# A change to a kernel

A Trainium2 kernel in raw Bass for eight cores. Each change is traced through the code before it is run; then its result is given, and at the end why.

## The inputs

From the reference program:

~~~python
kernel_name = 'mk_macaron_d2_jaxref_r4_1ac6cd'
~~~

The reference program's inputs, by name, type and shape, before any split over the cores:

~~~text
L0_attn_x: float32 [2, 2048, 256]
L0_attn_norm1_w: float32 [256]
L0_attn_norm2_w: float32 [256]
L0_attn_in_proj_w: float32 [1280, 256]
L0_attn_out_proj_w: float32 [256, 256]
L0_attn_fc_w: float32 [1024, 256]
L0_attn_proj_w: float32 [256, 1024]
L0_ffn_gamma: float32 [256]
L0_ffn_beta: float32 [256]
L0_ffn_w_q: float32 [2048, 256]
L0_ffn_keys: float32 [8, 64, 2, 128]
L0_ffn_key_in: float32 [4096, 256]
L0_ffn_key_out: float32 [4096, 256]
L1_attn_wq: float32 [16, 256, 16]
L1_attn_bq: float32 [16, 1, 16]
L1_attn_wk: float32 [16, 256, 16]
L1_attn_bk: float32 [16, 1, 16]
L1_attn_wv: float32 [16, 256, 16]
L1_attn_bv: float32 [16, 1, 16]
L1_attn_wo: float32 [256, 256]
L1_attn_bo: float32 [256]
L1_ffn_gate_W: float32 [256, 8]
L1_ffn_gate_b: float32 [8]
L1_ffn_expert_W: float32 [8, 256, 256]
L1_ffn_expert_b: float32 [8, 256]
~~~

## The kernel

This version passes the check below. Parts that the changes do not touch are left out, as marked.

~~~python
from contextlib import ExitStack
import numpy as np
import concourse.bass as bass
from concourse import mybir
F32 = mybir.dt.float32
F16 = mybir.dt.float16
BF16 = mybir.dt.bfloat16
U32 = mybir.dt.uint32
U16 = mybir.dt.uint16
ALU = mybir.AluOpType
ACT = mybir.ActivationFunctionType
AX_X = mybir.AxisListType.X
P = 128
D = 256
DH = D // P
LN_EPS = 1e-5
def wait_count(eng, sem, count):
    if count > 0:
        eng.wait_ge(sem, count)
# ... lines 20 to 34 left out
    def sb(self, name, shape, dt=F32):
        return self.stack.enter_context(self.nc.sbuf_tensor(f"{self.name}_{name}", shape, dt))
    def ps(self, name, shape, dt=F32):
        return self.stack.enter_context(self.nc.psum_tensor(f"{self.name}_{name}", shape, dt))
    def sem(self, name):
        self.sems.append(self.nc.alloc_semaphore(name=f"{self.name}_{name}"))
        return self.sems[-1]
# ... lines 42 to 53 left out
def row_statistics(c, st, NT, mean, rstd, var_eps=None, x=None, x_in=None):
# ... lines 55 to 61 left out
    def statistics(dve):
# ... lines 63 to 76 left out
        dve.scalar_tensor_tensor(out=w[1][:], in0=w[3][:], scalar=0.25, in1=w[2][:],
                                 op0=ALU.mult, op1=ALU.add).then_inc(var_ready, 1)
# ... lines 79 to 97 left out
def peer_ffn(nc, name, x, st, ident, ident16, NALL, NT, w, yT_dram, keys_dram, x_in=None):
    gamma, beta, w_q, keysT, key_inT, key_out = w
    H, K, NK, KD = 8, 8, 64, 128
    NE = NK * NK
    NJ = NE // P
    JG = 4
    NG = NJ // JG
    HK = H * K
    S = 2 * H * NK
    HM = P // 4
    NB = 4
    MQ = P // 2 // NB
    WS = 4096.0
    KS = 64.0
    PS = 16.0
    RING = 4
    LAG = 3
    LEAD = 4
    with Chip(nc, name) as c:
# ... lines 117 to 134 left out
        with Chip(nc, name + "a") as a:
# ... lines 136 to 139 left out
            RY = 4
# ... lines 141 to 185 left out
            with nc.Block() as block:
# ... lines 187 to 222 left out
                def _(dve):
                    statistics(dve)
                    def y_pair(i, k):
                        wait_count(dve, transposed, i - RY + 1)
                        for a in range(2):
                            t = 2 * i + a
                            ins = dve.tensor_scalar(y[:, i % RY, a, :], tile_of(x, t), mean[:, one(t)], rstd[:, one(t)],
                                                    ALU.subtract, ALU.mult)
                        ins.then_inc(y_ready, 1)
                    def stats_pair(i, k):
                        dve.wait_ge(yT_ready, i + 1)
                        for h in range(DH):
                            st = bst[:, h, i, :]
                            ins = dve.bn_stats(st, yT[:, i % RY, h, :, :].rearrange("p a n -> p (a n)"))
                        ins.then_inc(stats_done, 1)
# ... lines 238 to 250 left out
                    dve.tensor_scalar(rv[:], mv[:, :, 1], 1e-5, None, ALU.add).then_inc(var_ready, 1)
# ... lines 252 to 263 left out
                    dve.tensor_copy(xbias_wide[:], xbias[:].unsqueeze(2).broadcast_to([P, DH, P])).then_inc(affine_ready, 1)
# ... lines 265 to 307 left out
                def _(act):
# ... lines 309 to 324 left out
                    for n, pairs in enumerate(FOLDS):
                        pairs_of(act, FOLDS[n - 1] if n else 2, pairs, yT_pair)
                        act.wait_ge(folded, n + 1)
                        act.activation(wc[:, n // 2, (n % 2) * 512:(n % 2 + 1) * 512], psW[:, n % 2, :],
                                       ACT.Copy).then_inc(fold_copied, 1)
# ... lines 330 to 336 left out
                    for n in range(2):
                        act.wait_ge(shift_done, n + 1)
                        act.activation(shift_high[:, n * 512:(n + 1) * 512], psW[:, n, :], ACT.Copy, scale=KS)
                        act.activation(shift_wide[:, n * 512:(n + 1) * 512], psW[:, n, :], ACT.Copy, scale=KS
                                       ).then_inc(shift_copied, 1)
        with Chip(nc, name + "b") as b:
            sim = b.sb("sim", [P, S])
            top = b.sb("top", [P, 2 * H, K])
            topi = b.sb("topi", [P, 2 * H, K], U32)
            topf = b.sb("topf", [P, K, 2 * H], F16)
            pairs = b.sb("pairs", [P, H * K * K])
            pair = pairs[:].rearrange("p (h a b) -> p h a b", h=H, a=K)
            hot = pairs[:].bitcast(F16).rearrange("p (k n) -> p k n", k=K)
            best = b.sb("best", [P, K, H])
            pick = b.sb("pick", [P, K, H], U16)
            rank = b.sb("rank", [P, 2, HK], U16)
            ixy = b.sb("ixy", [P, 2, HK], F16)
            upper = b.sb("upper", [P, HK], F16)
            expo = b.sb("expo", [P, K, H])
            ex = b.sb("ex", [P, K, H])
            total = b.sb("total", [P, H])
            inv = b.sb("inv", [P, H])
            wt = b.sb("wt", [P, HK])
# ... lines 360 to 366 stand in the diff
            left = b.sb("left", [P, 2, HM, P], F16)
            right = b.sb("right", [P, 2, 2, HM, NJ], F16)
            A = b.sb("A", [P, 2, NJ, P])
            G = b.sb("G", [P, RING, JG * P])
            GP = b.sb("GP", [P, RING, 2, JG * P], F16)
            neg_ident = b.sb("neg_ident", [P, P], F16)
            BANKS = 3
            psO = b.ps("psO", [P, BANKS, 512])
# ... lines 375 to 377 left out
            psI = psS[:].bitcast(F16)
            sims_done, sim_copied, sim_used = (
                b.sem(n) for n in ("sims_done", "sim_copied", "sim_used"))
            expo_ready, ex_ready, cat_ready, cat_turned, catT_ready = (
                b.sem(n) for n in ("expo_ready", "ex_ready", "cat_ready", "cat_turned", "catT_ready"))
            factors_ready, built, A_ready = b.sem("factors_ready"), b.sem("built"), b.sem("A_ready")
# ... lines 384 to 389 stand in the diff
            out_high, out_low = b.sem("out_high"), b.sem("out_low")
            SPLITS = {(-LEAD, NG - 1): 4, (1 - LEAD, 0): 2, (1 - LEAD, 1): 2, (1 - LEAD, 2): 2,
                      (2 - LEAD, 0): 3, (2 - LEAD, 1): 3}
            assert sum(SPLITS.values()) == PIECES and JG * P == PIECE
            def splits(t, g):
                first = sum(n for at, n in SPLITS.items() if at < (t, g))
                return range(first, first + SPLITS.get((t, g), 0) if SPLIT_KEYS else first)
            def run(eng, step):
                for t in range(-LEAD, NT):
                    step(t, t // 2)
            def has(t):
# ... lines 401 to 406 stand in the diff
                @block.gpsimd
                def _(pool):
                    pool.iota(iota8[:], [[1, K], [0, 2 * HK]], base=0, channel_multiplier=0)
                    pool.iota(iota128[:], [[1, P]], base=0, channel_multiplier=0,
                              allow_small_or_imprecise_dtypes=True).then_inc(consts, 1)
                    def step(t, i, k=None):
                        for g in range(NG):
                            for i in splits(t, g):
                                pool.wait_ge(out_high, i + 1)
                                pool.tensor_tensor(piece_of(keyout, 1, i), G[:, i % RING, :], piece_of(keyout, 0, i),
                                                   ALU.subtract).then_inc(out_low, 1)
                    run(pool, step)
                @block.sync
                def _(sp):
                    def load_out_keys(i):
                        wait_count(sp, out_low, i - RING + 1)
                        src = key_out.rearrange("(c j) d -> c (j d)", j=NJ)
                        sp.dma_start(G[:, i % RING, :], src[:, i * PIECE:(i + 1) * PIECE]).then_inc(out_in[i % RING], 16)
                    def step(t, i, k=None):
                        k = t % 2 if k is None else k
                        u = t + LEAD
                        if has(u) and u >= LEAD:
                            wait_count(sp, o_done, NG * (u - RT + 1))
# ... lines 430 to 441 left out
                @block.tensor
                def _(pe):
                    PASSES = ((0, 0), (0, 1), (1, 0))
                    def experts(t, g, k, i):
                        if g == 0:
# ... lines 447 to 460 stand in the diff
                            pe.wait_ge(neg_ready, 1)
                        pe.wait_ge(high_ready, NG * t + g + 1)
# ... lines 463 to 469 stand in the diff
                            wait_count(pe, x_added, t - 1)
                        for j in range(JG):
                            jj = g * JG + j
                            for n, (gp, kp) in enumerate(PASSES):
                                mm = pe.matmul(psX[:, k, 0:D], GP[:, g % RING, gp, j * P:(j + 1) * P],
                                               keyout[:, kp, jj * D:(jj + 1) * D],
                                               start=(jj == 0 and n == 0), stop=(jj == NJ - 1 and n == 2))
                        mm.then_inc(prod_used, 1)
                    def build(u, q):
                        h = q // (NB // 2)
                        pe.wait_ge(factors_ready, 2 * u + h + 1)
                        wait_count(pe, A_ready, NB * u + q)
                        for n in range(MQ):
                            m = (q * MQ + n) % HM
                            for part in range(2):
                                for s in range(2):
                                    rows = slice(64 * s, 64 * s + 64)
# ... lines 487 to 499 left out
                    def turn(u):
                        pe.wait_ge(cat_ready, u + 1)
                        wait_count(pe, catT_ready, u)
                        wait_count(pe, sim_copied, 2 * min(u - 2 + LEAD, NT))
                        for n in range(NC):
                            mm = pe.transpose(psI[:, n * P:(n + 1) * P], cat[:, n, :, :].rearrange("p s n -> p (s n)"),
                                              ident16[:])
                        mm.then_inc(cat_turned, 1)
                    def step(t, i, k=None):
                        k = t % 2 if k is None else k
                        for g in range(NG):
# ... lines 511 to 513 left out
                                turn(t + 2)
                            if g % 2 == 1 and has(t + 1):
                                build(t + 1, g // 2)
                            if g >= LAG and has(t):
                                combine(t, g - LAG, k)
                            if g < LAG and has(t - 1):
# ... lines 520 to 526 stand in the diff
                    for g in range(NG - LAG, NG):
                        combine(NT - 1, g, 1)
                @block.scalar
                def _(act):
                    def split_high(t, g):
                        for i in splits(t, g):
                            act.wait_ge(out_in[i % RING], 16 * (i // RING + 1))
                            act.activation(piece_of(keyout, 0, i), G[:, i % RING, :], ACT.Copy, scale=KS)
                            act.activation(G[:, i % RING, :], G[:, i % RING, :], ACT.Copy, scale=KS).then_inc(out_high, 1)
                    def high(t, g):
                        act.wait_ge(prod_ready, NG * t + g + 1)
# ... lines 538 to 551 stand in the diff
                            if has(t):
                                act.wait_ge(o_done, NG * t + g + 1)
                                wait_count(act, prod_ready, NG * t + g - RING + 1)
                                act.activation(G[:, g % RING, :], bank(t, g), ACT.Gelu, scale=1 / KS
                                               ).then_inc(gelu_done, 1)
                            if has(before(t, g, 1)[0]):
                                high(*before(t, g, 1))
                            if g == 2 and has(t + 2):
                                v = t + 2
                                act.wait_ge(cat_turned, v + 1)
# ... lines 562 to 570 stand in the diff
                                turned = topf[:].rearrange("p k r -> p r k")
                                act.activation(turned[:, 0:H, :], topi[:, 0:H, :], ACT.Copy, scale=2.0)
                                act.activation(turned[:, H:2 * H, :], topi[:, H:2 * H, :], ACT.Copy).then_inc(topf_ready, 1)
                            if g % 2 == 1 and has(t + 1):
                                q = g // 2
                                act.wait_ge(built, NB * (t + 1) + q + 1)
                                wait_count(act, prod_ready, NG * t)
                                dst = A[:, 1 - k, :, :].rearrange("p j (s m) -> p s j m", s=2)[:, :, :, q * MQ:(q + 1) * MQ]
                                src = psA[:].rearrange("p s (m j) -> p s j m", j=NJ)
                                act.activation(dst, src, ACT.Copy, scale=PS / WS).then_inc(A_ready, 1)
# ... lines 581 to 588 stand in the diff
                    run(act, step)
                    high(NT - 1, NG - 1)
                    low(NT - 1, NG - 2)
                    low(NT - 1, NG - 1)
                @block.vector
                def _(dve):
                    flat = lambda ap: ap.rearrange("p h k -> p (h k)")
                    def product(t, g, k):
                        dve.wait_ge(gelu_done, NG * t + g + 1)
                        if g == 0:
                            dve.wait_ge(A_ready, NB * t + NB)
                        dve.tensor_tensor(bank(t, g), G[:, g % RING, :],
# ... lines 601 to 626 stand in the diff
                                if r % H == 0:
                                    dve.wait_ge(sim_copied, 2 * u + r // H + 1)
                                dve.max(top[:, r, :], sim[:, r * NK:(r + 1) * NK])
                        elif g == 1:
                            dve.drain()
                            for r in range(2 * H):
                                ins = dve.max_index(topi[:, r, :], top[:, r, :], sim[:, r * NK:(r + 1) * NK])
                            ins.then_inc(sim_used, 1)
                            dve.tensor_tensor(pair, top[:, 0:H, :].unsqueeze(3).broadcast_to([P, H, K, K]),
                                              top[:, H:2 * H, :].unsqueeze(2).broadcast_to([P, H, K, K]), ALU.add)
                        elif g == 2:
                            dve.drain()
                            for r in range(H):
                                dve.max(best[:, :, r], pair[:, r, :, :].rearrange("p a b -> p (a b)"))
                        elif g == 3:
                            dve.drain()
                            dve.tensor_tensor(expo[:], best[:], best[:, 0:1, :].broadcast_to([P, K, H]),
                                              ALU.subtract).then_inc(expo_ready, 1)
                            for r in range(H):
                                dve.max_index(pick[:, :, r], best[:, :, r], pair[:, r, :, :].rearrange("p a b -> p (a b)"))
                        elif g == 4:
# ... lines 648 to 651 left out
                            dve.tensor_tensor(hot, rank[:].rearrange("p a n -> p (a n)").unsqueeze(1).broadcast_to([P, K, 2 * HK]),
                                              iota8[:], ALU.is_equal)
                        elif g == 5:
                            dve.wait_ge(topf_ready, u + 1)
                            hv = hot.rearrange("p k (a r h) -> p (k a) r h", a=2, h=H)
                            of = topf[:].rearrange("p k (a h) -> p (k a) h", a=2).unsqueeze(2).broadcast_to([P, 2 * K, K, H])
                            dve.tensor_tensor(hv, hv, of, ALU.mult)
                        elif g == 6:
                            for width in (K // 2, K // 4):
                                dve.drain()
                                dve.tensor_tensor(hot[:, 0:width], hot[:, 0:width], hot[:, width:2 * width], ALU.add)
                            dve.drain()
                            dve.tensor_tensor(ixy[:].rearrange("p a n -> p (a n)"), hot[:, 0], hot[:, 1], ALU.add)
                            dve.drain()
                            dve.tensor_scalar(upper[:], ixy[:, 1, :], float(NJ), None, ALU.is_ge)
                        else:
                            twice = lambda ap: ap.unsqueeze(1).broadcast_to([P, 2, HK])
                            dve.wait_ge(ex_ready, u + 1)
                            dve.tensor_reduce(total[:], ex[:].rearrange("p k h -> p h k"), AX_X, ALU.add)
                            dve.drain()
                            wait_count(dve, cat_turned, u)
                            dve.reciprocal(inv[:], total[:])
                            dve.scalar_tensor_tensor(out=cat[:, 0, :, :], in0=twice(ixy[:, 1, :]), scalar=float(NJ),
                                                     in1=twice(ixy[:, 0, :]), op0=ALU.is_ge, op1=ALU.add)
                            dve.scalar_tensor_tensor(out=cat[:, 1, :, :], in0=twice(upper[:]), scalar=-float(NJ),
                                                     in1=twice(ixy[:, 1, :]), op0=ALU.mult, op1=ALU.add)
                            dve.drain()
                            weighted = lambda out: dve.scalar_tensor_tensor(
                                out=out, in0=ex[:], scalar=WS, in1=inv[:].unsqueeze(1).broadcast_to([P, K, H]),
                                op0=ALU.mult, op1=ALU.mult)
                            weighted(wt[:].rearrange("p (k h) -> p k h", h=H))
                            for n in range(2):
                                weighted(cat[:, 2, n, :].rearrange("p (k h) -> p k h", h=H))
# ... lines 685 to 690 stand in the diff
                        dve.scalar_tensor_tensor(out=xt, in0=psX[:, k, 0:D], scalar=0.5 / (PS * KS), in1=xt,
                                                 op0=ALU.mult, op1=ALU.add).then_inc(x_added, 1)
                    def row_stats(t):
                        dve.bn_stats(st[:, t, :], x[:, t, :])
                    def step(t, i, k=None):
                        k = t % 2 if k is None else k
                        for g in range(NG):
                            if g == LAG + 1 and has(t - 1):
                                add_x(t - 1, 1 - k)
                            if g == 3 and has(t + 1):
                                factors(t + 1, 1, 3, 1 - k)
                            if g == 7 and has(t + 2):
# ... lines 703 to 708 stand in the diff
                                factors(t + 2, 0, g - 4, k)
                            if g == LAG + 2 and (has(t - 1) or has(t + 3)):
                                dve.drain()
                                if has(t - 1):
                                    row_stats(t - 1)
                            if has(t + 3):
# ... lines 715 to 718 left out
                    add_x(NT - 1, 1)
                    dve.drain()
                    row_stats(NT - 1)
def moe_ffn(nc, name, x, st, ident, NT, w, tokens=None, x_stored=None):
    gate_w, gate_b, expert_w, expert_b = w
    E, KTOP = 8, 2
    SCORE_EPS, W_MIN = 1e-4, 0.1
    KS = 512.0
# ... lines 727 to 730 left out
    with Chip(nc, name) as c:
# ... lines 732 to 745 left out
        ex = c.sb("ex", [P, GT, E])
        total = c.sb("total", [P, GT])
# ... lines 748 to 761 left out
        w_high, w_split, parts_ready = c.sem("w_high"), c.sem("w_split"), c.sem("parts_ready")
        gate_done, gate_copied = c.sem("gate_done"), c.sem("gate_copied")
        group_done = c.sem("group_done")
        logits_done, diff_ready, ex_ready, comb_ready = (
            c.sem(n) for n in ("logits_done", "diff_ready", "ex_ready", "comb_ready"))
# ... lines 767 to 772 left out
        def has(n):
            return 0 <= n < NGR
# ... lines 775 to 788 left out
        with nc.Block() as block:
            @block.gpsimd
            def _(pool):
                pool.iota(iota[:], [[1, E]], base=0, channel_multiplier=0).then_inc(consts, 1)
                def step(n, k):
                    for half in range(2 if has(n + 1) else 0):
                        pool.wait_ge(turn_copied, turns_before(n + 1) + half + 1)
                        tiles = slice(2 * half, 2 * half + 2)
                        pool.tensor_tensor(yTp[:, 1 - k, 1, tiles, :, :], yT[:, 1 - k, tiles, :, :],
                                           yTp[:, 1 - k, 0, tiles, :, :], ALU.subtract).then_inc(parts_ready, 1)
# ... lines 799 to 811 left out
            def _(pe):
# ... lines 813 to 849 left out
                def duo(n, u, k):
# ... lines 851 to 853 left out
                    if ep == 0:
                        pe.wait_ge(parts_ready, 2 * n + tp + 1)
# ... lines 856 to 879 left out
            def _(act):
# ... lines 881 to 892 left out
                def step(n, k):
# ... lines 894 to 896 left out
                    if n == -1:
                        act.wait_ge(w_in, 16 * (3 + DH))
                        for h in range(DH):
                            act.activation(ewp[:, 0, h, :], ew[:, h, :], ACT.Copy, scale=KS).then_inc(w_high, 1)
                    if has(n):
                        copy_comb(n)
                    if has(n + 1):
# ... lines 904 to 907 left out
                        act.activation(ex[:], diff[:], ACT.Exp).then_inc(ex_ready, 1)
                run(act, step)
            @block.vector
            def _(dve):
                statistics(dve)
                def normalise(n):
                    wait_count(dve, turned, turns_before(n - 1) + 2 if n > 0 else 0)
                    for a in range(GT):
                        t = GT * n + a
                        ins = dve.tensor_scalar(y[:, a, :], tile_of(x, t), mean[:, one(t)], rstd[:, one(t)],
                                                ALU.subtract, ALU.mult)
                    ins.then_inc(y_ready, 1)
# ... lines 920 to 927 left out
                def route_weights(n, k, piece):
                    wide = lambda ap: ap.unsqueeze(2).broadcast_to([P, GT, E])
                    if piece == 0:
                        dve.wait_ge(ex_ready, n + 1)
# ... lines 932 to 958 left out
                def combine(n, u, k):
                    ep, tp = u % (E // 2), u // (E // 2)
                    for q in range(2):
# ... lines 962 to 965 left out
                        for a in range(2):
                            ta = 2 * tp + a
                            xt = tile_of(x, GT * n + ta)
                            ins = dve.scalar_tensor_tensor(out=xt, in0=psY[:, u % 2, a, q * D:(q + 1) * D],
                                                           scalar=comb[:, k, ta, e:e + 1], in1=xt,
                                                           op0=ALU.mult, op1=ALU.add)
                    ins.then_inc(duo_used, 1)
                def add_bias(n, half):
# ... lines 974 to 977 left out
                    dve.tensor_tensor(xt, psB[:], xt, ALU.add).then_inc(bias_added, 1)
                dve.wait_ge(consts, 1)
                def step(n, k):
                    if n == -1:
                        normalise(0)
                        for h in range(DH):
                            dve.wait_ge(w_high, h + 1)
                            dve.scalar_tensor_tensor(out=ewp[:, 1, h, :], in0=ew[:, h, :], scalar=KS, in1=ewp[:, 0, h, :],
                                                     op0=ALU.mult, op1=ALU.subtract).then_inc(w_split, 1)
                        dve.tensor_scalar(eb[:], eb[:], KS, None, ALU.mult).then_inc(w_split, 1)
# ... lines 988 to 1013 left out
def recurrent_block(nc, name, x, st, ident, NT, SEQ, w):
    norm1, norm2, in_projT, out_projT, fcT, projT = w
    HD = 16
# ... lines 1017 to 1023 left out
    KS = 512.0
# ... lines 1025 to 1027 left out
    with Chip(nc, name) as c:
# ... lines 1029 to 1057 left out
        ms, root2, r2, r2t = (c.sb(n, [P, GT]) for n in ("ms", "root2", "r2", "r2t"))
# ... lines 1059 to 1062 left out
        PR = 3
# ... lines 1064 to 1083 left out
        def before(n, uses):
            return sum(uses(e) for e in range(-2, n))
# ... lines 1086 to 1109 left out
        with nc.Block() as block:
# ... lines 1111 to 1234 left out
            def _(act):
# ... lines 1236 to 1239 left out
                def copy_turned(dst, parts, base, half):
                    cols = slice(2 * half * P, 2 * (half + 1) * P)
                    src = psT[:].rearrange("p (h n) -> p h n", h=DH)
                    act.wait_ge(turned, base + half + 1)
                    act.activation(dst[:, :, cols], src, ACT.Copy)
                    act.activation(parts[:, 0, :, cols], src, ACT.Copy).then_inc(turn_copied, 1)
                def mean_square(n):
# ... lines 1247 to 1252 left out
                    act.activation(root2[:], ms[:], ACT.Sqrt, bias=r_eps[:], scale=1.0 / D).then_inc(root2_ready, 1)
                def hid_parts_high(n, m):
                    act.wait_ge(emptied, fc_base(n) + m + 1)
                    act.activation(hidp[:, 0, m, :], hid[:, m, :], ACT.Copy).then_inc(hid_high, 1)
# ... lines 1257 to 1261 left out
                def in_weights_high(hh):
                    act.wait_ge(w_scaled, hh + 1)
                    act.activation(wip[:, 0, hh, :], wi[:, hh, :], ACT.Copy, scale=KS).then_inc(w_high, 1)
                def step(n, k):
# ... lines 1266 to 1269 left out
                    if runs(n + 1):
                        wait_count(act, mixed_ready, n)
                        for m in range(TILES_P):
                            act.wait_ge(filled, proj_base(n) + m + 1)
                            dst = FIVE[1 - k][:, m // DH, m % DH, :]
                            src = psR[:, (proj_base(n) + m) % PR, :]
                            part = "qkvag"[m // DH]
                            if part in "qv":
                                ins = act.activation(dst, src, ACT.Copy, scale=1 / KS)
                            elif part == "k":
                                ins = act.activation(dst, src, ACT.Tanh, scale=1 / KS)
                            elif part == "a":
                                ins = act.activation(dst, src, ACT.Sigmoid, bias=two_bias[:], scale=1 / KS)
                            else:
                                ins = act.activation(dst, src, ACT.Sigmoid, scale=1 / KS)
                            ins.then_inc(emptied, 1)
# ... lines 1286 to 1296 left out
                    if runs(n - 1):
# ... lines 1298 to 1302 left out
                        for m in range(MF):
                            act.wait_ge(filled, fc_base(n) + m + 1)
                            act.activation(hid[:, m, :], psR[:, (fc_base(n) + m) % PR, :], ACT.Silu, scale=1 / KS).then_inc(emptied, 1)
# ... lines 1306 to 1308 left out
                    if n == -1:
                        act.wait_ge(w_scaled, DH + 1)
                        for w, parts in REST:
                            act.activation(parts[:, 0, :, :], w, ACT.Copy, scale=KS).then_inc(w_high, 1)
                run(act, step)
            @block.vector
            def _(dve):
# ... lines 1316 to 1321 left out
                dve.tensor_scalar(t1[:], t3[:], 1e-6, None, ALU.add).then_inc(sq1_ready, 1)
# ... lines 1323 to 1333 left out
                def in_weights_low(hh):
                    dve.wait_ge(w_high, hh + 1)
                    dve.scalar_tensor_tensor(out=wip[:, 1, hh, :], in0=wi[:, hh, :], scalar=KS, in1=wip[:, 0, hh, :],
                                             op0=ALU.mult, op1=ALU.subtract).then_inc(weights_ready, 1)
# ... lines 1338 to 1345 left out
                def normalise(n):
                    wait_count(dve, turned, turns_h1(n - 3) + 2 if n > 0 else 0)
                    for b in range(GT):
                        t = GT * n + b
                        ins = dve.tensor_scalar(y[:, b, :], tile_of(x, t), mean[:, one(t)], scale1[:, one(t)],
                                                ALU.subtract, ALU.mult)
                    ins.then_inc(y_ready, 1)
                def second_norm(n):
# ... lines 1354 to 1358 left out
                    for b in range(GT):
                        ins = dve.tensor_scalar(h2[:, b, :], x1[:, b, :], r2[:, b:b + 1], None, ALU.mult)
                    ins.then_inc(h2_ready, 1)
# ... lines 1362 to 1367 left out
                def recurrence(n, parity):
# ... lines 1369 to 1410 left out
                    dve.tensor_tensor(mixed[:], acc[:], v, ALU.add).then_inc(mixed_ready, 1)
                def finish(n):
# ... lines 1413 to 1415 left out
                    dve.scalar_tensor_tensor(out=xs, in0=psM[:].rearrange("p a n -> p (a n)"), scalar=RES / KS, in1=xs,
                                             op0=ALU.mult, op1=ALU.add).then_inc(mlp_added, 1)
                def first_residual(n):
# ... lines 1419 to 1425 left out
                    dve.scalar_tensor_tensor(out=x1f, in0=psX[:].rearrange("p a n -> p (a n)"), scalar=RES, in1=x1f,
                                             op0=ALU.mult, op1=ALU.add).then_inc(x1_ready, 1)
# ... lines 1428 to 1431 left out
                def split_rest(e):
                    w, parts = REST[e]
                    dve.wait_ge(w_high, DH + e + 1)
                    dve.scalar_tensor_tensor(out=parts[:, 1, :, :], in0=w, scalar=KS, in1=parts[:, 0, :, :],
                                             op0=ALU.mult, op1=ALU.subtract).then_inc(weights_ready, 1)
# ... lines 1437 to 1471 left out
def attention(nc, name, x, st, ident, identb, NB, NOWN, w, q_dram, k_dram, max_dram):
    wqk, bqk, wv, bv, woT, bo = w
    NH, HD = 16, 16
    NT = NB + NOWN
# ... lines 1476 to 1483 left out
    SCALE = float(1.0 / np.sqrt(HD))
    KB = 4
    ST = NOWN
    VC = 32
    GT = 4
    NG = NT // GT
# ... lines 1490 to 1492 left out
    with Chip(nc, name) as c:
        vaug = c.sb("vaug", [P, NH, NB, HD + 1])
        att = c.sb("att", [P, NH, ST, HD])
        with Chip(nc, name + "a") as a:
# ... lines 1497 to 1519 left out
            with nc.Block() as block:
# ... lines 1521 to 1524 left out
                def _(sp):
# ... lines 1526 to 1534 left out
                    for k in range(2):
                        sp.wait_ge(stored[k], 16 * 3 * DH * len(range(k, NG, 2)))
                @block.vector
                def _(dve):
                    statistics(dve)
                    def normalise(g):
                        wait_count(dve, turned, 2 * (g - 1))
                        for q in range(GT):
                            t = g * GT + q
                            ins = dve.tensor_scalar(y[:, g % 2, q, :], x[:, t, :], mean[:, one(t)], rstd[:, one(t)],
                                                    ALU.subtract, ALU.mult)
                        ins.then_inc(y_ready, 1)
                    def values(g):
                        wide = lambda ap: ap.rearrange("p (n e) -> p n e", n=NH)
                        dve.wait_ge(v_done, g + 1)
                        for t in range(GT):
                            ins = dve.tensor_tensor(vaug[:, :, GT * g + t, 0:HD],
                                                    wide(psV[:, t // 2, (t % 2) * D:(t % 2 + 1) * D]),
                                                    wide(bv_sb[:]), ALU.add)
                        ins.then_inc(v_copied, 1)
# ... lines 1555 to 1628 left out
        with Chip(nc, name + "b") as u_:
# ... lines 1630 to 1640 left out
            inv = u_.sb("inv", [P, ST])
# ... lines 1642 to 1663 left out
            with nc.Block() as block:
# ... lines 1665 to 1753 left out
                def _(act):
                    for n in steps:
                        for t in range(ST):
                            if runs(n):
                                wait_count(act, pv_done, ST * n + t - RP + 1)
                                for kb in range(KB):
                                    at = NB * n + KB * t + kb
                                    act.wait_ge(keys_done, at + 1)
                                    act.activation(pt[:, (ST * n + t) % RP, kb, :], psE[:, at % 3, :], ACT.Exp,
                                                   scale=SCALE).then_inc(exp_ready, 1)
                            if t == 1 and runs(n - 1):
                                act.wait_ge(pv_done, ST * n)
                                wait_count(act, o_turned, n - 1)
                                act.activation(oS[:], psO[:], ACT.Copy).then_inc(o_copied, 1)
                @block.vector
                def _(dve):
                    dve.wait_ge(consts, 1)
                    part_of = lambda j: mcat[:, j * ST:(j + 1) * ST]
                    def maxima(v):
# ... lines 1773 to 1783 left out
                        dve.tensor_tensor(part_of(2), mr[:], part_of(1), ALU.subtract).then_inc(m_ready, 1)
                    for n in steps:
                        for t in range(ST):
# ... lines 1787 to 1800 left out
                            if t == T_OUT and runs(n - 1):
# ... lines 1802 to 1804 left out
                                dve.tensor_reduce(osum[:], ov[:, :, 0:HD + 1, :], AX_X, ALU.add).then_inc(slot_read, 1)
# ... lines 1806 to 1810 left out
        with Chip(nc, name + "c") as o:
# ... lines 1812 to 1818 left out
            with nc.Block() as block:
# ... lines 1820 to 1824 left out
                def _(dve):
# ... lines 1826 to 1832 left out
                    for t in range(ST):
                        dve.wait_ge(projected, t + 1)
                        xt = x[:, NB + t, :]
                        dve.tensor_tensor(xt, psY[:, t % 2, 0:D], xt, ALU.add).then_inc(added, 1)
# ... lines 1837 to 1904 left out
def build(nc, a, out, q_dram, k_dram, max_dram, yT_dram, keys_dram):
    tokens = out.rearrange("(t p) d -> p t d", p=P)
    x_in = a["x"].rearrange("(t p) d -> p t d", p=P)
    NALL, NB, NOWN = x_in.shape[1], SEQ // P, tokens.shape[1]
# ... lines 1909 to 1925 left out
def kernel(L0_attn_x, L0_attn_norm1_w, L0_attn_norm2_w, L0_attn_in_proj_w, L0_attn_out_proj_w, L0_attn_fc_w,
# ... lines 1927 to 1931 left out
    weights = {
# ... lines 1933 to 1943 left out
    weights = {n: np.ascontiguousarray(v) for n, v in weights.items()}
# ... lines 1945 to 1966 left out
~~~

## The check

Each version is built for the chip and then run in the instruction-level simulator with its race detector on. The run must end, and the outputs must be finite and agree with the reference within bounds. A version can fail by a data race, a semaphore race, a deadlock, NaN or inf, wrong values, a read of memory that it has not written, or a refusal by the build. The simulator fills memory that was never written with NaN and refuses most reads of bytes that still belong to an earlier tile.

## Change 1, to the kernel above

~~~diff
--- before.py
+++ after.py
@@ -360,7 +360,7 @@
             NC = 4
             RUN = 4
             cat = b.sb("cat", [P, NC, 2, HK], F16)
-            catT = b.sb("catT", [P, 2, NC, P // 2, RUN], F16)
+            catT = b.sb("catT", [P, 2, 2, NC, HM, RUN], F16)
             iota8 = b.sb("iota8", [P, K, 2 * HK], U16)
             iota128 = b.sb("iota128", [P, P], F16)
             spot = b.sb("spot", [P, HM, NJ], F16)
@@ -384,6 +384,7 @@
             o_done, gelu_done, prod_ready, prod_used, x_added = (
                 b.sem(n) for n in ("o_done", "gelu_done", "prod_ready", "prod_used", "x_added"))
             high_ready, rest_ready, parts_ready = b.sem("high_ready"), b.sem("rest_ready"), b.sem("parts_ready")
+            vec_parts_ready = b.sem("vec_parts_ready")
             neg_ready, topf_ready = b.sem("neg_ready"), b.sem("topf_ready")
             consts = b.sem("consts")
             out_in = [b.sem(f"out_in{k}") for k in range(RING)]
@@ -401,6 +402,13 @@
                 return 0 <= t < NT
             def bank(t, g):
                 return psO[:, (NG * t + g) % BANKS, :]
+            VEC_LOWS = (1, 2, 4, 5)
+            LOWS = tuple(g for g in range(NG) if g not in VEC_LOWS)
+            def wait_parts(eng, t, g):
+                if g in VEC_LOWS:
+                    eng.wait_ge(vec_parts_ready, len(VEC_LOWS) * t + VEC_LOWS.index(g) + 1)
+                else:
+                    eng.wait_ge(parts_ready, len(LOWS) * t + LOWS.index(g) + 1)
             def before(t, g, back):
                 return divmod(NG * t + g - back, NG)
             with nc.Block() as block:
@@ -447,14 +455,15 @@
                             pe.wait_ge(y_in[t % RT], 16 * (t // RT + 1))
                         if t == 0 and g == 0 and not SPLIT_KEYS:
                             pe.wait_ge(keys_there, 16 * len(KEYS))
-                        wait_count(pe, parts_ready, NG * t + g + 1 - BANKS)
+                        if has(before(t, g, BANKS)[0]):
+                            wait_parts(pe, *before(t, g, BANKS))
                         for j in range(JG):
                             for h in range(DH):
                                 at = h * NE + (g * JG + j) * P
                                 for n, (kp, yp) in enumerate(PASSES):
                                     mm = pe.matmul(bank(t, g)[:, j * P:(j + 1) * P], keyin[:, kp, at:at + P],
                                                    yTp[:, t % RT, yp, h, :], start=(j == 0 and h == 0 and n == 0),
-                                                   stop=False, skip_group_check=True)
+                                                   stop=(g in VEC_LOWS and n == 2), skip_group_check=True)
                         mm.then_inc(o_done, 1)
                     def subtract(t, g):
                         if t == 0 and g == 0:
@@ -463,7 +472,7 @@
                         pe.matmul(bank(t, g), neg_ident[:], GP[:, g % RING, 0, :], start=False, stop=True,
                                   skip_group_check=True).then_inc(rest_ready, 1)
                     def combine(t, g, k):
-                        pe.wait_ge(parts_ready, NG * t + g + 1)
+                        wait_parts(pe, t, g)
                         if t == 0 and g == 0 and SPLIT_KEYS:
                             pe.wait_ge(out_low, PIECES)
                         if g == 0:
@@ -520,7 +529,7 @@
                                 combine(t - 1, NG - LAG + g, 1 - k)
                             if g in (3, 5) and has(t + LEAD):
                                 similarities(t + LEAD, g // 5)
-                            if has(before(t, g, 1)[0]):
+                            if has(before(t, g, 1)[0]) and before(t, g, 1)[1] in LOWS:
                                 subtract(*before(t, g, 1))
                     run(pe, step)
                     subtract(NT - 1, NG - 1)
@@ -538,14 +547,14 @@
                         wait_count(act, prod_used, NG * t + g - RING + 1)
                         act.activation(GP[:, g % RING, 0, :], bank(t, g), ACT.Copy).then_inc(high_ready, 1)
                     def low(t, g):
-                        act.wait_ge(rest_ready, NG * t + g + 1)
+                        act.wait_ge(rest_ready, len(LOWS) * t + LOWS.index(g) + 1)
                         act.activation(GP[:, g % RING, 1, :], bank(t, g), ACT.Copy).then_inc(parts_ready, 1)
                     def step(t, i, k=None):
                         k = t % 2 if k is None else k
                         u = t + LEAD
                         for g in range(NG):
                             split_high(t, g)
-                            if has(before(t, g, 2)[0]):
+                            if has(before(t, g, 2)[0]) and before(t, g, 2)[1] in LOWS:
                                 low(*before(t, g, 2))
                             if t == 0 and g == 0 and SPLIT_KEYS:
                                 act.wait_ge(out_low, PIECES)
@@ -562,9 +571,10 @@
                                 wait_count(act, factors_ready, 2 * v - 2)
                                 for s in range(2):
                                     src = psI[64 * s:64 * s + 64, 0:NC * P].rearrange("p (n s m) -> p n s m", n=NC, s=2)
-                                    ins = act.activation(catT[64 * s:64 * s + 64, k, :, :, :],
-                                                         src[:, :, s, :].unsqueeze(3).broadcast_to([64, NC, P // 2, RUN]),
-                                                         ACT.Copy)
+                                    for h in range(2):
+                                        ins = act.activation(catT[64 * s:64 * s + 64, k, h, :, :, :],
+                                                             src[:, :, s, h * HM:(h + 1) * HM].unsqueeze(3)
+                                                             .broadcast_to([64, NC, HM, RUN]), ACT.Copy)
                                 ins.then_inc(catT_ready, 1)
                             if g == 3 and has(t + 3):
                                 act.wait_ge(sim_used, t + 4)
@@ -581,8 +591,8 @@
                             if g == 6 and has(t + 3):
                                 act.wait_ge(expo_ready, t + 4)
                                 act.activation(ex[:], expo[:], ACT.Exp, scale=1 / KS).then_inc(ex_ready, 1)
-                            if g in (4, 6) and has(u):
-                                half = g // 6
+                            if g in (4, 7) and has(u):
+                                half = g // 7
                                 act.wait_ge(sims_done, 2 * u + half + 1)
                                 wait_count(act, sim_used, u)
                                 act.activation(sim[:, half * 512:(half + 1) * 512], psS[:], ACT.Copy).then_inc(sim_copied, 1)
@@ -601,26 +611,26 @@
                                           A[:, k, g * JG:(g + 1) * JG, :].rearrange("p j n -> p (j n)"),
                                           ALU.mult).then_inc(prod_ready, 1)
                     def factors(u, h, stage, k):
-                        ms = slice(h * HM, (h + 1) * HM)
                         def cells(ap):
                             return ap.rearrange("p m (c r) -> p m c r", r=RUN)
                         def count(width):
                             return (iota128[:, 0:width].rearrange("p (c r) -> p c r", r=RUN).unsqueeze(1)
                                     .broadcast_to([P, HM, width // RUN, RUN]))
                         def row(n, width):
-                            return catT[:, k, n, ms, :].unsqueeze(2).broadcast_to([P, HM, width // RUN, RUN])
+                            return catT[:, k, h, n, :, :].unsqueeze(2).broadcast_to([P, HM, width // RUN, RUN])
                         if stage == 0:
                             dve.wait_ge(catT_ready, u + 1)
                             wait_count(dve, built, NB * (u - 1) + (NB // 2) * (h + 1))
                             dve.tensor_tensor(cells(left[:, h]), count(P), row(0, P), ALU.is_equal)
                         elif stage == 1:
                             dve.tensor_tensor(cells(spot[:]), count(NJ), row(1, NJ), ALU.is_equal)
-                        elif stage == 2:
+                        else:
                             dve.drain()
-                            dve.tensor_tensor(cells(right[:, h, 1]), cells(spot[:]), row(3, NJ), ALU.mult)
-                        else:
-                            dve.tensor_tensor(cells(right[:, h, 0]), cells(spot[:]), row(2, NJ), ALU.mult
-                                              ).then_inc(factors_ready, 1)
+                            C = NJ // RUN
+                            once = cells(spot[:]).unsqueeze(1).broadcast_to([P, 2, HM, C, RUN])
+                            weights = catT[:, k, h, 2:4, :, :].unsqueeze(3).broadcast_to([P, 2, HM, C, RUN])
+                            dve.tensor_tensor(right[:, h].rearrange("p n m (c r) -> p n m c r", r=RUN), once, weights,
+                                              ALU.mult).then_inc(factors_ready, 1)
                     def picks(u, g):
                         if g == 0:
                             for r in range(2 * H):
@@ -685,6 +695,10 @@
                             dve.drain()
                             dve.tensor_tensor(cat[:, 3, :, :], twice(wt[:]), cat[:, 2, :, :], ALU.subtract
                                               ).then_inc(cat_ready, 1)
+                    def low(t, g):
+                        dve.wait_ge(high_ready, NG * t + g + 1)
+                        dve.tensor_tensor(GP[:, g % RING, 1, :], bank(t, g), GP[:, g % RING, 0, :], ALU.subtract
+                                          ).then_inc(vec_parts_ready, 1)
                     def add_x(t, k):
                         dve.wait_ge(prod_used, NG * t + NG)
                         xt = tile_of(x, t)
@@ -703,6 +717,8 @@
                                 factors(t + 2, 0, 3, k)
                             if has(t):
                                 product(t, g, k)
+                                if g - 1 in VEC_LOWS:
+                                    low(t, g - 1)
                             if g < 3 and has(t + 1):
                                 factors(t + 1, 1, g, 1 - k)
                             if 4 <= g < 7 and has(t + 2):
~~~

### Trace

1. Hunks in order.
- `catT` goes from `[P, 2, NC, P // 2, RUN]` to `[P, 2, 2, NC, HM, RUN]`. HM = 32, so the bytes are equal.
- A new semaphore `vec_parts_ready` is added.
- `VEC_LOWS` = (1,2,4,5), `LOWS` = (0,3,6,7), and `wait_parts` picks the semaphore.
- `experts` waits through `wait_parts` and gains a `stop` flag. `combine` does the same wait.
- `subtract` (PE) and `low` (ACT) run only for LOWS.
- The ACT fill of `catT` is split by h.
- The second similarity copy moves from g=6 to g=7.
- `factors` loses the separate stage 2 and stage 3 bodies. One `else` writes both halves of `right[:, h]` and increments `factors_ready`.
- A DVE `low` is defined and called after `product(t, g)` for g-1 in VEC_LOWS.

2. `catT` layout. The write for partitions 64s..64s+63 goes to `catT[.., k, h, :, :, :]` from `src[:, :, s, h*HM:(h+1)*HM]`, with shape [64,4,32,4] on both sides. Two halves cover all 64 m values. The two instructions per s stand on one in-order queue, and the last of four carries `.then_inc(catT_ready, 1)`. `row` reads `catT[:, k, h, n]`, written under the same index. This closes.

3. Operands of the merged multiply. NJ = 4096/128 = 32 and C = 8. The shape is [128, 2, 32, 8, 4] on all three. Output `right[:, h]` is one contiguous run of 2048. `once` is a step-0 pair over 1024 contiguous elements. `weights` has n step 128 and m step 4 with count 32, so n and m fold into one dimension of 64, then c at step 0, then r. Each folds to at most three free dimensions. All are fp16 in SBUF, and both inputs start at partition 0. No fault is visible.

4. New low path in PSUM. Does DVE read `bank(t, g)` while ACT reads it? `dve.wait_ge(high_ready, NG * t + g + 1)` comes after ACT's Gelu and Copy of that bank. The `product` of that bank stands earlier on DVE, and ACT's `high` waits `prod_ready` for it. `bank(t, g)` is the only PSUM input, `GP[.., 0, :]` is SBUF, and the output is SBUF. Overwriting `GP[.., 1, :]` is covered because `high` waited `prod_used` before `high_ready`. Ordered.

5. Counts of `wait_parts`. For t=0: g=1 gives vec 1, g=2 vec 2, g=4 vec 3, g=5 vec 4, and g=1 of t=1 gives vec 5. For LOWS: 1, 2, 3, 4, then 5. `subtract` runs one slot later for 0, 3, 6 and 7, with 7 at the next t's g=0 or in the tail. ACT `low` waits `rest_ready` at 4t+index+1, and the tail `low(NT - 1, 6)` and `low(NT - 1, 7)` are both in LOWS. For the experts' bank reuse, g=3 waits (t,0), g=4 waits (t,1) and g=0 waits (t-1,5). The first three experts of t=0 skip the wait, as `has` is false. The counts agree.

6. Circular wait? DVE at step g waits `gelu_done` for g, then `high_ready` for g-1. ACT at g issues the Gelu of g and then `high(g-1)`, which needs `prod_ready` of g-1, issued by DVE one step earlier. PE experts g=4 need vec low 1, issued at DVE g=2. No cycle.

7. `stop` becomes True at n=2 for VEC_LOWS, also for h=0 before h=1 adds. The Trainium skill says `last_mm` behaves as no flag, so h=1 with start False still accumulates. `skip_group_check=True` is on these calls.

8. Similarity copy at g=7: PE issues half 1 at g=5 and ACT copies at g=7. The next reader is DVE `picks(u, 0)` on row H at the following t, and it waits `sim_copied` 2u+2. Before ACT's g=7 come `ex_ready` (g=6) and `expo_ready` (DVE g=3). These do not depend on that copy. Fine.

9. Callers of `factors`. The old scheme had stages 0,1,2 from `factors(t + 1, 1, g, 1 - k)` at g<3 and `factors(t + 2, 0, g - 4, k)` at g=4..6, plus stage 3 from `if g == 3 and has(t + 1): factors(t + 1, 1, 3, 1 - k)` and from the g=7 line `factors(t + 2, 0, 3, k)`. Are the stage 3 calls removed? The diff shows the g=7 call as context and touches neither. So stage 2 and stage 3 both enter `else`. Each half is multiplied twice and `factors_ready` is raised twice: 4 per u instead of 2.

10. Consumer: `pe.wait_ge(factors_ready, 2 * u + h + 1)`. For u=0, DVE at t=-2 runs g=6 (count 1) and g=7 (count 2), both for h=0. For h=1 it runs at t=-1: g=2 (count 3) and g=3 (count 4). PE `build(0, 2)` at t=-1, g=5 has h=1 and needs 2. The value 2 was reached at t=-2, before `right[:, 1]` was written at all.

11. Does another wait order `build(0, 2)` behind the g=2 multiply? `wait_count(pe, A_ready, NB * u + q)` asks for 2. ACT gives that at t=-1, g=3, after `act.wait_ge(sim_used, t + 4)`, which is 3. DVE raises 3 in `picks(2, 1)` at t=-1, g=1. That covers `left[:, 1]` (g=0) and `spot` (g=1), but the writes of `right[:, 1]` follow at g=2 and g=3.
- `turn(1)` waits `cat_ready` 2, from DVE at t=-2, g=7: also earlier.
- `similarities(3, 0)` at g=3 concerns sim copies. Its waits are left out, but from DVE an ACT copy of u=2 itself waits only for `sim_used` 2.
- Experts and combine of t=-1 do not exist, so their `wait_parts` gives nothing here.
- ACT's `expo_ready` wait is at g=6, too late.
So no printed line orders the PE read of `right[:, 1]` behind the DVE writes.

12. In time, after `sim_used` 3 DVE has the 512-element `pair` add, then the 2048-element multiply, some max work and the second multiply at g=3. ACT has two small copies and a 1024-element copy before PE is released. These are close, so PE reads either overlap the writes or come before them. If wholly before, the bytes are unwritten, which is a possible other label. The missing order holds on every schedule. The second multiply also rewrites bytes that PE may be reading.

13. Later trips: at t=0, g=5, `wait_parts` on (0,2) happens to follow DVE's g=3 multiply, which may order that case, while `factors_ready` runs ever further ahead. No deadlock comes from surplus increments. All increments are from DVE in order, so the semaphore itself is not raced.

14. Weighing: the one fault is the doubled `factors_ready`. It is met first at `build(0, 2)`, where PE reads `right[:, 1]` with no order against the two DVE multiplies. The race detector should report that as a data race. A read of unwritten bytes is the runner-up, depending on timing.

Verdict before the run: it fails with a data race (chance of passing: 4 in 100).

### Result

The version read memory that it had not written, or went out of bounds.

~~~text
RuntimeError: Attempt to read data for sbuf tensor peer0b_right (id: 62) accessed memory that's potentially conflicting with
  - peer0a_yTh (line 36, 
~~~

## Trying a fix

Steps 9 to 11 found this fault: the surviving stage 3 calls advance `factors_ready` early. `peer0b_right` is the operand `build(0, 2)` reads unwritten; `peer0a_yTh` likely occupied those bytes before. The message is cut after "line 36,". Both calls, at g == 3 and g == 7, must go.

~~~diff
--- before.py
+++ after.py
@@ -712,8 +712,4 @@
                             if g == LAG + 1 and has(t - 1):
                                 add_x(t - 1, 1 - k)
-                            if g == 3 and has(t + 1):
-                                factors(t + 1, 1, 3, 1 - k)
-                            if g == 7 and has(t + 2):
-                                factors(t + 2, 0, 3, k)
                             if has(t):
                                 product(t, g, k)
~~~

Each half now raises `factors_ready` once, so `build(0, 2)` needs count 2, reached only after the multiply of `right[:, 1]` at t=-1, g=2. The wait for 2 * v - 2 before `catT` is refilled again means both halves of v - 2. No new wait arises. The remaining risk is a fault that the early stop hid, in the vector `low` path or the later similarity copy; their counts and orders appear sound, so passing is likely. Chance of passing: 88 in 100.

The patched version passed the check.

The run confirms that one call per half restores the count on which `build` waits; the patched version was not run on a chip. The lines of `build` that name its matmul operands are left out, and the message names the tensor but not the trip. That `build(0, 2)` made the refused read is therefore drawn from its wait, the message and the run that passed. The patch cures the fault: it keeps the merged multiply and adds no wait. It gives up only the repeated multiplies. Changing `else:` to `elif stage == 2:` would also do, leaving the stage 3 calls empty. The vector `low` path passed with the rest, but was not tested alone.

## Why change 1 failed

The deciding rule is in the code: `2 * u + h + 1` assumes one increment of `factors_ready` per finished half. Before the change, stage 2 had no increment and stage 3 had one, so the count equalled the finished halves.

A chip could be harmed too (not run). The Trainium skill's architecture page says that engines synchronize only through semaphores, and no printed wait holds PE back, so matmuls can consume stale factors.

The trace in hindsight. Steps 9 to 11 reach the real cause. Step 14 and the verdict chose the wrong label: "The race detector should report that as a data race", with unwritten bytes as runner-up. Step 12 called the two sides close without adding times. From `sim_used` 3, the Trainium skill's timings give ACT two 64-element copies and one of 1024, about 1.5 µs. DVE has the 512-element fp32 `pair` add, about 0.7 µs, then a multiply of 2048 elements, about 1.2 µs even in the two-per-cycle mode. The write would finish near 1.9 µs or later. These sums are rough: they favour a read that starts before the write has finished, but do not show one that starts before the write has begun. These are also the first writes to `right[:, 1]`, so a read that comes before the first of them has started meets bytes that this tensor has not yet written.

For later trips, step 13 looked only at `build(1, 2)`. `build(1, 0)` waits for 3, a value reached by u=0's half 1 at t=-1, g=2, before u=1's half 0 is written at g=6. Its remaining order depends partly on where `turn` stands, which is not printed.

To carry over. When stages that end in a semaphore increment are merged, list every remaining call and recount the increments per trip against the consumer's wait formula. If the early consumer reaches bytes on their first use, add up both engines' times, since the checker may report an unwritten read instead of a race.
